# Splitting the final tile's last product and its output stores into column pieces, with the last LoRA product moved between them

A Trainium2 kernel in raw Bass, reviewed for correctness before it was run.

## The reference

~~~python
import numpy as np
import jax
import jax.numpy as jnp
def _softmax(x, axis=-1):
    return jax.nn.softmax(x, axis=axis)
def _gelu(x):
    return jax.nn.gelu(x, approximate=True)
def _silu(x):
    return jax.nn.silu(x)
def _sigmoid(x):
    return jax.nn.sigmoid(x)
def _layernorm(x, axis=-1, eps=1e-05):
    m = jnp.mean(x, axis=axis, keepdims=True)
    v = jnp.var(x, axis=axis, keepdims=True)
    return (x - m) / jnp.sqrt(v + eps)
def _scatter_add(tgt, idx, src, axis=0):
    return tgt.at[idx].add(src)
def _segment_sum(src, seg, n):
    return jax.ops.segment_sum(src, seg, n)
kernel_name = 'mk_vit_tower_d1_tok_img4096_r4_6351e1'
def setup_inputs(seed: int=0):
    np.random.seed(seed)
    _w = jnp.asarray
    def _rec_inputs():
        import jax
        import jax.numpy as jnp
        _rk = jax.random.key(seed)
        x = -0.00348982 + 0.707501 * jax.random.normal(jax.random.fold_in(_rk, 1), (32, 128, 64, 2), jnp.float32)
        return x
    x = _rec_inputs()
    def _L0_tok_setup():
        import jax, jax.numpy as jnp
        import numpy as np
        H, N, S, CH, LEN = (128, 64, 128, 1, 1024)
        def _s4d_kernel(log_dt, C, B, inv_A_real, A_imag, L):
            dt = jnp.exp(log_dt)
            Cc = C[..., 0] + 1j * C[..., 1]
            Bc = B[..., 0] + 1j * B[..., 1]
            A = -jnp.exp(inv_A_real) + 1j * A_imag
            rep = H // A.shape[0]
            A = jnp.tile(A, (rep, 1))
            Bc = jnp.tile(Bc, (rep, 1))
            dtA = A * dt[:, None]
            Cc = Bc[None, :, :] * Cc
            Cc = Cc * (jnp.exp(dtA) - 1.0) / A
            ell = jnp.arange(L, dtype=jnp.float32)
            V = jnp.exp(dtA[:, :, None] * ell)
            K = 2.0 * jnp.einsum('chn,hnl->chl', Cc, V).real
            return K.astype(jnp.float32)
        key = jax.random.key(seed)
        k1, k2 = jax.random.split(key, 2)
        log_dt = jax.random.uniform(k1, (H,), minval=float(np.log(0.001)), maxval=float(np.log(0.1))).astype(jnp.float32)
        inv_A_real = jnp.full((S, N), float(np.log(0.5)), dtype=jnp.float32)
        A_imag = jnp.tile((np.pi * jnp.arange(N, dtype=jnp.float32))[None, :], (S, 1))
        B = jnp.stack([jnp.ones((S, N), jnp.float32), jnp.zeros((S, N), jnp.float32)], axis=-1)
        C = (jax.random.normal(k2, (CH, H, N, 2)) * 0.5 ** 0.5).astype(jnp.float32)
        return {'log_dt': log_dt, 'C': C, 'B': B, 'inv_A_real': inv_A_real, 'A_imag': A_imag, 'L': LEN}
    _L0_tok_all = _L0_tok_setup()
    _L0_tok_in = {k: v for k, v in _L0_tok_all.items() if k in ('log_dt', 'B', 'inv_A_real', 'A_imag')}
    del _L0_tok_all
    def _L0_attn_setup():
        import jax, jax.numpy as jnp
        import numpy as np
        IN_FEATURES = 1024
        OUT_FEATURES = 1024
        WEIGHT_SPARSITY = 0.9
        key = jax.random.key(seed)
        kx, kw, km, kb = jax.random.split(key, 4)
        x = jax.random.normal(kx, (4, 512, IN_FEATURES), dtype=jnp.float32)
        dense_w = jax.random.normal(kw, (OUT_FEATURES, IN_FEATURES), dtype=jnp.float32)
        mask = jax.random.uniform(km, (OUT_FEATURES, IN_FEATURES)) >= WEIGHT_SPARSITY
        weight = dense_w * mask.astype(jnp.float32)
        bias = jax.random.uniform(kb, (OUT_FEATURES,), dtype=jnp.float32)
        return {'x': x, 'weight': weight, 'bias': bias}
    _L0_attn_all = _L0_attn_setup()
    _L0_attn_in = {k: v for k, v in _L0_attn_all.items() if k in ('weight', 'bias')}
    del _L0_attn_all
    def _L0_ffn_setup():
        import jax, jax.numpy as jnp
        import numpy as np
        SCALE = 16.0 / 8.0
        key = jax.random.key(seed)
        ks = jax.random.split(key, 6)
        B, S, IN, OUT, E, R = (4, 512, 1024, 1024, 4, 8)
        x = jax.random.normal(ks[0], (B, S, IN), dtype=jnp.float32)
        W = jax.random.normal(ks[1], (OUT, IN), dtype=jnp.float32) * 0.02
        b = jax.random.normal(ks[2], (OUT,), dtype=jnp.float32) * 0.02
        A = jax.random.normal(ks[3], (E, R, IN), dtype=jnp.float32) * 0.02
        Bm = jax.random.normal(ks[4], (E, OUT, R), dtype=jnp.float32) * 0.02
        Wr = jax.random.normal(ks[5], (E, IN), dtype=jnp.float32) * 0.02
        return {'x': x, 'W': W, 'b': b, 'A': A, 'Bm': Bm, 'Wr': Wr}
    _L0_ffn_all = _L0_ffn_setup()
    _L0_ffn_in = {k: v for k, v in _L0_ffn_all.items() if k in ('W', 'b', 'A', 'Bm', 'Wr')}
    del _L0_ffn_all
    return {'x': x, 'L0_tok_log_dt': _L0_tok_in['log_dt'], 'L0_tok_B': _L0_tok_in['B'], 'L0_tok_inv_A_real': _L0_tok_in['inv_A_real'], 'L0_tok_A_imag': _L0_tok_in['A_imag'], 'L0_attn_weight': _L0_attn_in['weight'], 'L0_attn_bias': _L0_attn_in['bias'], 'L0_ffn_W': _L0_ffn_in['W'], 'L0_ffn_b': _L0_ffn_in['b'], 'L0_ffn_A': _L0_ffn_in['A'], 'L0_ffn_Bm': _L0_ffn_in['Bm'], 'L0_ffn_Wr': _L0_ffn_in['Wr']}
def reference(x, L0_tok_log_dt, L0_tok_B, L0_tok_inv_A_real, L0_tok_A_imag, L0_attn_weight, L0_attn_bias, L0_ffn_W, L0_ffn_b, L0_ffn_A, L0_ffn_Bm, L0_ffn_Wr):
    import jax
    import jax.numpy as jnp
    def _L0_tok_ref(log_dt, C, B, inv_A_real, A_imag, L):
        import jax, jax.numpy as jnp
        import numpy as np
        H, N, S, CH, LEN = (128, 64, 128, 1, 1024)
        def _s4d_kernel(log_dt, C, B, inv_A_real, A_imag, L):
            dt = jnp.exp(log_dt)
            Cc = C[..., 0] + 1j * C[..., 1]
            Bc = B[..., 0] + 1j * B[..., 1]
            A = -jnp.exp(inv_A_real) + 1j * A_imag
            rep = H // A.shape[0]
            A = jnp.tile(A, (rep, 1))
            Bc = jnp.tile(Bc, (rep, 1))
            dtA = A * dt[:, None]
            Cc = Bc[None, :, :] * Cc
            Cc = Cc * (jnp.exp(dtA) - 1.0) / A
            ell = jnp.arange(L, dtype=jnp.float32)
            V = jnp.exp(dtA[:, :, None] * ell)
            K = 2.0 * jnp.einsum('chn,hnl->chl', Cc, V).real
            return K.astype(jnp.float32)
        return _s4d_kernel(log_dt, C, B, inv_A_real, A_imag, L)
    def _L0_attn_ref(x, weight, bias):
        import jax, jax.numpy as jnp
        import numpy as np
        IN_FEATURES = 1024
        OUT_FEATURES = 1024
        WEIGHT_SPARSITY = 0.9
        return jnp.einsum('bsi,oi->bso', x, weight) + bias
    def _L0_ffn_ref(x, W, b, A, Bm, Wr):
        import jax, jax.numpy as jnp
        import numpy as np
        SCALE = 16.0 / 8.0
        base_out = jnp.einsum('bsi,oi->bso', x, W) + b
        gates = jax.nn.softmax(jnp.einsum('bsi,ei->bse', x, Wr), axis=-1)
        proj_r = jnp.einsum('bsi,eri->bser', x, A)
        lora_out = jnp.einsum('bser,eor->bseo', proj_r, Bm)
        lora_mix = jnp.einsum('bse,bseo->bso', gates * SCALE, lora_out)
        return base_out + lora_mix
    h = _L0_tok_ref(L0_tok_log_dt, x, L0_tok_B, L0_tok_inv_A_real, L0_tok_A_imag, 1024)
    h = h + _L0_attn_ref(_layernorm(h, axis=-1), L0_attn_weight, L0_attn_bias)
    h = h + _L0_ffn_ref(_layernorm(h, axis=-1), L0_ffn_W, L0_ffn_b, L0_ffn_A, L0_ffn_Bm, L0_ffn_Wr)
    return h
_drawn_inputs = setup_inputs
def setup_inputs(seed=0):
    import zlib
    import numpy as np
    out = dict(_drawn_inputs(seed))
    spreads = {'L0_tok_inv_A_real': (-0.6931471824645996, 0.2)}
    factors = {'L0_ffn_b': 30.175, 'L0_ffn_A': 8.0, 'L0_ffn_Bm': 8.0, 'L0_ffn_Wr': 8.0}
    for name, (base, spread) in spreads.items():
        noise = np.random.default_rng([zlib.crc32(name.encode()), seed]).standard_normal(out[name].shape)
        drawn = base * np.exp(spread * noise) if base else spread * noise
        out[name] = jnp.asarray(drawn.astype(out[name].dtype))
    for name, factor in factors.items():
        out[name] = (out[name] * factor).astype(out[name].dtype)
    return out
~~~

## The kernel before

This version passed the check below.

Parts that the change does not touch are left out, as marked.

~~~python
from contextlib import ExitStack
from math import factorial, log, pi
import concourse.bass as bass
from concourse import mybir
F32 = mybir.dt.float32
F32R = mybir.dt.float32r
F16 = mybir.dt.float16
BF16 = mybir.dt.bfloat16
U32 = mybir.dt.uint32
U16 = mybir.dt.uint16
ALU = mybir.AluOpType
ACT = mybir.ActivationFunctionType
AX = mybir.AxisListType
P = 128
C, H, N = 32, 128, 64
L = 1024
E, R = 4, 8
ER = E * R
G = ER + E
KB = L // P
HT = 8
TT = HT * C
TILES = H // HT
SUB = TT // P
HS = P // C
KL = 3 * ER + 2
HALF = L // 2
XSCALE = 256.0
WSCALE = 2.0 ** 14
LORA_SCALE = 2.0
EPS = 1e-5
MAGIC = 1.5 * 2.0 ** 23
TWO_PI_HI = 6.28125
TWO_PI_LO = 2 * pi - TWO_PI_HI
TURN_HI = 0.15915493667125702
TURN_LO = 1 / (2 * pi) - TURN_HI
LN2 = log(2)
LN2_HI = 0.693359375
LN2_LO = LN2 - LN2_HI
EXPS = 14
NOT_SIGN = 0x7FFFFFFF
EXPONENT = 0x7F800000
ROOT = 2.0 ** 64
SPLITS = (0, 1, 2, 3, 4, 5, 6, 8, 9, 7, 10, 11, 12, 13, 14, 15)
LOWS = (0, 1, 2, 3, 4, 5, 6, 8, 7, 9, 10, 11, 12, 13, 14, 15)
BELOW_PI = 3.1415925
BELOW_TWO_PI = 6.283185
KA = 4
WL = L // KA
NA = KA + 2
USCALE = 64.0
WHOLE = 4
BY_PE = 3
PE_BLOCKS = 6
PRE = EXPS + 31
BIAS_COLUMN = 2.0 ** 15
LORA_POWER = 2.0 ** 16
FIRST = 2
ACT_FROM = 6
A11, A12, S1, S2, S4, S3, A22 = range(7)
FORMS = 7
EACH = 8
LOWERED = 6
T1, T3, T2, T4 = range(4)
def at_least(engine, semaphore, value):
    if isinstance(value, int) and value <= 0:
        return
    engine.wait_ge(semaphore, value)
def program(nc, x, log_dt, B, inv_A_real, A_imag, attn_w, attn_b, ffn_w, ffn_b, lora_a, lora_b,
            gate_w, out):
    with ExitStack() as ctx:
        def sb(name, shape, dt=F32):
            return ctx.enter_context(nc.sbuf_tensor(name, shape, dt))
        def sem(name):
            return ctx.enter_context(nc.semaphore(name))
        wa_hi = sb("wa_hi", [P, KB, L], F16)
        wa_lo = sb("wa_lo", [P, KB, L], F16)
        wf_hi = sb("wf_hi", [P, KB, L], F16)
        wf_lo = sb("wf_lo", [P, KB, L], F16)
        wg = sb("wg", [P, KB, 2, G], F16)
        lb = sb("lb", [P, KB, P], F16)
        ident = sb("ident", [P, P])
        steps_b = sb("steps_b", [P, WL])
        steps_a = sb("steps_a", [P, NA])
        standard = sb("standard", [P, 1])
        half_pi = sb("half_pi", [P, 1])
        quarter = sb("quarter", [P, 1])
        eps = sb("eps", [P, 1])
        q1 = sb("q1", [P, KA, H])
        q2 = sb("q2", [P, KA, H])
        z_re = sb("z_re", [P, H])
        z_turn = sb("z_turn", [P, H])
# ... lines 93 to 100 left out
        x_t = sb("x_t", [P, 2, TT])
        phase = sb("phase", [P, HS, WL])
        decay = sb("decay", [P, HS, WL])
        turn = sb("turn", [P, HS, WL])
        u_split = sb("u_split", [P, SUB, 2, HS, WL], F16)
        m = sb("m", [P, HS, KA * C])
        m_split = sb("m_split", [P, SUB, 2, HS, KA * C], F16)
        m_top = sb("m_top", [P, 4])
        m_scale = sb("m_scale", [P, 8])
        m_im = sb("m_im", [P, HS, KA * C])
        y = sb("y", [P, L])
        x1_tok = sb("x1_tok", [P, L])
# ... lines 113 to 151 left out
        def by_token(buffer, part):
            return buffer.bitcast(F16).rearrange("p (s l) -> p s l", s=2)[:, part, :]
        def x1_part(part, first=False):
            return (x2[:, 1, :] if first else x1[:, :]).bitcast(F16).rearrange("p (s k t) -> p s k t", s=2, k=KB)[:, part, :, :]
        def x2_part(i, part):
            return x2[:, i, :].bitcast(F16).rearrange("p (s k t) -> p s k t", s=2, k=KB)[:, part, :, :]
        def form_part(f, part):
            return forms[:, f, :].bitcast(F16).rearrange("p (s k t) -> p s k t", s=2, k=KB // 2)[:, part, :, :]
        def form_rows(f):
# ... lines 161 to 170 left out
        ps_g1 = ctx.enter_context(nc.psum_tensor("ps_g1", [P, 2, HALF], F32))
        ps_g2 = ctx.enter_context(nc.psum_tensor("ps_g2", [P, 2, HALF], F32))
        ps_a = ctx.enter_context(nc.psum_tensor("ps_a", [P, 2, HALF], F32))
        ps_x = ctx.enter_context(nc.psum_tensor("ps_x", [P, HALF], F32))
        ps_p = ctx.enter_context(nc.psum_tensor("ps_p", [P, HALF], F32))
# ... lines 176 to 328 left out
        def before(t, i):
            return (t - 1, 1) if i == 0 else (t, 0)
        def lora_rows(o):
            return lb[0:KL, 4 * o:4 * o + 4, :].rearrange("p a b -> p (a b)")
        def quadrant(p, i, o):
            return residual[:, p, i, o * HALF:(o + 1) * HALF]
        def by_act(T, i):
# ... lines 336 to 340 left out
        def _(sp):
# ... lines 342 to 350 left out
            def turn_x(T):
                sp.wait_ge(s_xh, SUB * (T - BY_PE + 1))
                sp.wait_ge(s_xt_sb, T)
                sp.dma_start_transpose(x_halves_t.rearrange("p i q k -> p (i q) k"),
                                       x_halves.rearrange("p i q k -> p (i q k)")).then_inc(s_xht, 16)
            def turn_weights(first, end):
                for n in range(first, end):
                    for part in range(2):
# ... lines 359 to 372 left out
            def turn_x1(t, i):
# ... lines 374 to 378 left out
                sp.wait_ge(s_hi1, 2 * t + i + 1)
                sp.dma_start_transpose(x1_part(0, first), by_token(x1_tok[:, :], 0)).then_inc(s_x1, 16)
                sp.wait_ge(s_lo1, 2 * t + i + 1)
                sp.dma_start_transpose(x1_part(1, first), by_token(x1_tok[:, :], 1)).then_inc(s_x1, 16)
            def turn_lora(t, i):
                at_least(sp, s_g2, 2 * t + i)
# ... lines 385 to 397 left out
            def store_rows(t, i, p):
                for q in range(HS):
                    sp.dma_start(out_rows[HT * t + HS * i + q, :, :], residual[q * C:(q + 1) * C, p, i, :])\
                        .then_inc(s_out[i], 16)
            def store(t, i):
                sp.wait_ge(s_result, 2 * t + i + 1)
                store_rows(t, i, t % 2)
            def store_pair(t, i, p):
                sp.wait_ge(s_taken, EACH * (t - FIRST) + (5, 8)[i])
                store_rows(t, i, p)
            def load_again(j):
# ... lines 409 to 421 left out
            def turn_form(t, f, lowered, used):
# ... lines 423 to 427 left out
                else:
                    sp.wait_ge(s_product, EACH * (t - FIRST - 1) + used)
                sp.dma_start_transpose(
                    forms[:, f, :].bitcast(F16).rearrange("p (a t) -> p a t", t=P),
                    form_tok[:, form_slot(f), :, :].rearrange("p s l -> p (s l)")).then_inc(s_form_t[f], 16)
            def turn_first_forms(t):
                turn_form(t, A11, 1, 1)
# ... lines 435 to 441 left out
            def turn_pair_lora(t):
                if isinstance(t, int) and t == FIRST:
                    sp.wait_ge(s_g2, 2 * FIRST)
                else:
                    sp.wait_ge(s_product, EACH * (t - FIRST))
                sp.wait_ge(s_pair_soft, 7 * (t - FIRST) + 7)
                sp.dma_start_transpose(lora_t_pair[:, :, :], lora_split_pair[:, :, :].rearrange("p a b -> p (a b)"))\
                    .then_inc(s_pair_t, 16)
            def load_lora_a(rows, landed):
                sp.dma_start(rows[0:ER, :], lora_a.rearrange("e r i -> (e r) i")).then_inc(landed, 16)
                sp.dma_start(rows[ER:G, :], gate_w).then_inc(landed, 16)
            def load_weight(first, end):
                for n in range(first, end):
                    rows = attn_rows[n] if n < KB else ffn_rows[n - KB]
# ... lines 456 to 468 left out
            sp.dma_start(lbb, ffn_b.rearrange("(j p) -> p j", p=P),
                         allow_slow_non_contiguous=True).then_inc(s_lb, 16)
            sp.wait_ge(s_norm, 2)
            turn_x1(0, 0)
# ... lines 473 to 511 left out
            turn_x1(3, 0)
            turn_x(4)
            turn_sums(3)
            turn_second_forms(2)
            def step(t, p, stored=True, loads=True, turns=True):
                if stored:
                    store_pair(t - 2, 1, p)
                if loads:
                    load_x(t + 2)
                turn_third_forms(t - 1)
                turn_x1(t, 1)
                turn_pair_lora(t - 1)
                turn_form(t - 1, S3, 6, 6)
                turn_first_forms(t)
                if turns:
                    turn_x1(t + 1, 0)
                if loads:
                    turn_x(t + 2)
                store_pair(t - 1, 0, 1 - p)
                turn_second_forms(t)
            step(3, 1, stored=False)
            for t in range(4, TILES - 2):
                step(t, t % 2)
            step(TILES - 2, 0, loads=False)
            step(TILES - 1, 1, loads=False, turns=False)
            turn_third_forms(TILES - 1)
            turn_form(TILES - 1, S3, 6, 6)
            store_pair(TILES - 2, 1, 0)
            turn_pair_lora(TILES - 1)
            store_pair(TILES - 1, 0, 1)
            t, tau = TILES - 1, TILES - 1 - FIRST
            for o in range(2):
                sp.wait_ge(s_taken, EACH * tau + 7 + o)
                for q in range(HS if o == 0 else 2):
                    sp.dma_start(out_rows[HT * t + HS + q, :, o * HALF:(o + 1) * HALF],
                                 residual[q * C:(q + 1) * C, 1, 1, o * HALF:(o + 1) * HALF]).then_inc(s_out[1], 16)
            sp.wait_ge(s_out[0], 64 * TILES)
            sp.wait_ge(s_out[1], 64 * (TILES - 1) + 128)
        @block.tensor
        def _(pe):
            def turn_x(T):
                pe.wait_ge(s_x, 64 * T + 64)
                at_least(pe, s_xt_sb, T)
                for part in range(2):
                    for i in range(SUB):
                        rows = x_raw[:, i, :, :].rearrange("p d (n r) -> p r (d n)", r=2)[:, part, :]
                        mm = pe.transpose(ps_x[:, part * TT + i * P:part * TT + (i + 1) * P], rows,
                                          ident[:, :])
                mm.then_inc(s_xt, 1)
            def s4(T, i):
                whole_words = isinstance(T, int) and 2 * T + i < WHOLE
                if whole_words:
                    pe.wait_ge(s_u, 2 * T + i + 1)
                    pe.wait_ge(s_m, 2 * T + i + 1)
                    products = ((m[:, :, :], turn[:, :, :]),)
                else:
                    pe.wait_ge(s_u_lo, 2 * T + i + 1 - WHOLE)
                    pe.wait_ge(s_m_lo, 2 * T + i + 1 - WHOLE)
                    products = [(m_split[:, i, a, :, :], u_split[:, i, b, :, :]) for a, b in ((0, 0), (0, 1), (1, 0))]
                at_least(pe, s_xn1, 2 * T + i)
                for a in range(KA):
                    for k, (stationary, moving) in enumerate(products):
                        for q in range(HS):
                            mm = pe.matmul(ps_a[q * C:(q + 1) * C, a // 2, (a % 2) * WL:(a % 2 + 1) * WL],
                                           stationary[:, q, a * C:(a + 1) * C], moving[:, q, :],
                                           start=k == 0, stop=k == len(products) - 1)
                mm.then_inc(s_s4, 1)
            def attn_part(t, i, ks, halves=(0, 1), ps=ps_g1):
                for k in ks:
                    for part, ws in ((0, wa_hi), (0, wa_lo), (1, wa_hi)):
                        for o in halves:
                            mm = pe.matmul(ps[:, o, :], x1_part(part, ps is ps_g2)[:, k, :], ws[:, k, o * HALF:(o + 1) * HALF],
                                           start=k == 0 and part == 0 and ws is wa_hi,
                                           stop=k == KB - 1 and part == 1)
                return mm
            def attn(t, i):
                pe.wait_ge(s_x1, 32 * (2 * t + i + 1))
                at_least(pe, s_h2, 2 * t + i)
                attn_part(t, i, range(KB)).then_inc(s_g1, 1)
            def add_squares(rows, ps, first, last):
                upper = rows.bitcast(BF16).rearrange("p (l s) -> p s l", s=2)[:, 1, :]
                for k in range(KB):
                    part = upper[:, k * P:(k + 1) * P]
                    mm = pe.matmul(ps, part, part, start=first and k == 0, stop=last and k == KB - 1)
                return mm
            def square_attn(first, end):
                for n in range(first, end):
                    pe.wait_ge(s_wload[n], 16)
                    mm = add_squares(raw_block(n), ps_g2[:, 0, 0:P], n == 0, n == KB - 1)
                if end == KB:
                    mm.then_inc(s_norm, 1)
            def square_ffn(first, end):
                for n in range(first, end):
                    pe.wait_ge(s_wload[n], 16)
                    add_squares(raw_block(n), ps_p[:, 0:P], n == KB, False)
            def square_lora_a():
                pe.wait_ge(s_wgn, 32)
                add_squares(wg_norm_rows, ps_p[:, 0:P], False, True).then_inc(s_norm, 1)
            def turn_weight(n):
                for ps, ks in attn_pieces(n):
# ... lines 612 to 723 left out
            def plain(row, column):
                def weights(w, k):
                    return (wf_hi, wf_lo)[w][:, KB // 2 * row + k, column * HALF:(column + 1) * HALF]
                return weights
            def added(f):
                def weights(w, k):
                    return combined[:, f, w, k, :]
                return weights
            def project_pair(t):
                tau = t - FIRST
                for f in (A11, A12, S1, A22):
                    pe.wait_ge(s_form_t[f], 16 * tau + 16)
                if isinstance(t, int) and t == FIRST:
                    pe.wait_ge(s_proj_sum, 4 * FIRST)
                    pe.wait_ge(s_wg_gap, 5)
                else:
                    pe.wait_ge(s_pair_sum, 2 * tau)
                for i, first, second in ((0, A11, A12), (1, S1, A22)):
                    at = 2 * G * i
                    for f, rows in ((first, wg[:, 0:KB // 2, :, :]),
                                    (second, wg_diff[:, :, :, :] if i else wg[:, KB // 2:KB, :, :])):
                        for k in range(KB // 2):
                            pe.matmul(ps_p[:, at:at + 2 * G], form_part(f, 0)[:, k, :],
                                      rows[:, k, :, :].rearrange("p a b -> p (a b)"),
                                      start=f == first and k == 0, stop=False)
                            mm = pe.matmul(ps_p[:, at:at + G], form_part(f, 1)[:, k, :], rows[:, k, 0, :], start=False,
                                           stop=f == second and k == KB // 2 - 1)
                mm.then_inc(s_pair, 1)
            def product_1(t):
                pe.wait_ge(s_form_t[A11], 16 * (t - FIRST) + 16)
                if isinstance(t, int) and t == FIRST:
                    pe.wait_ge(s_result, 2 * FIRST)
                else:
                    pe.wait_ge(s_taken, EACH * (t - FIRST))
                add_form(bank_a, A11, plain(0, 0), True).then_inc(s_product, 1)
            def product_2(t):
                pe.wait_ge(s_form_t[A12], 16 * (t - FIRST) + 16)
                if not isinstance(t, int) or t > FIRST:
                    pe.wait_ge(s_taken, EACH * (t - FIRST) - 1)
                add_form(bank_b, A12, plain(1, 0), True)
            def product_5(t):
                pe.wait_ge(s_form_t[S1], 16 * (t - FIRST) + 16)
                if isinstance(t, int) and t == FIRST:
                    pe.wait_ge(s_sum_t, 256)
                add_form(bank_c, S1, added(T1), True).then_inc(s_product, 1)
            def product_6(t):
                pe.wait_ge(s_form_t[S2], 16 * (t - FIRST) + 16)
                pe.wait_ge(s_taken, EACH * (t - FIRST) + 1)
                add_form(bank_a, S2, added(T2), False).then_inc(s_product, 1)
            def second_products(t):
                tau = t - FIRST
                pe.wait_ge(s_pair_t, 16 * tau + 16)
                add_lora(bank_b, 0, 0).then_inc(s_product, 1)
                pe.wait_ge(s_form_t[S4], 16 * tau + 16)
                pe.wait_ge(s_taken, EACH * tau + 2)
                add_form(bank_c, S4, plain(1, 1), False)
                add_lora(bank_c, 0, 1).then_inc(s_product, 1)
                pe.wait_ge(s_form_t[S3], 16 * tau + 16)
                pe.wait_ge(s_taken, EACH * tau + 3)
                add_form(bank_a, S3, added(T3), False).then_inc(s_product, 1)
                pe.wait_ge(s_form_t[A22], 16 * tau + 16)
                pe.wait_ge(s_taken, EACH * tau + 4)
                add_form(bank_b, A22, added(T4), True)
                add_lora(bank_b, 1, 0).then_inc(s_product, 1)
            def last_lora(t):
                pe.wait_ge(s_taken, EACH * (t - FIRST) + 6)
                add_lora(bank_a, 1, 1).then_inc(s_product, 1)
            def pair_step(t, ended=True):
                s4(t, 1)
                if ended:
                    last_lora(t - 2)
                attn(t, 0)
                project_pair(t - 1)
                product_1(t - 1)
                product_2(t - 1)
                product_5(t - 1)
                product_6(t - 1)
                if not isinstance(t, int) or t < TILES - 1:
                    s4(t + 1, 0)
                attn(t, 1)
                second_products(t - 1)
            step(1, 0)
            step(1, 1)
            step(2, 0)
            s4(3, 0)
            attn(2, 1)
            pair_step(3, ended=False)
            with pe.Fori(4, TILES - 1) as t:
                pair_step(t)
            t = TILES - 1
            pair_step(t)
            last_lora(t - 1)
            product_2(t)
            product_1(t)
            project_pair(t)
            product_5(t)
            product_6(t)
            second_products(t)
            last_lora(t)
        @block.scalar
        def _(act):
            def copy_x(T):
                act.wait_ge(s_xt, T + 1)
                at_least(act, s_terms, 4 * T)
                act.activation(x_t[:, :, :].rearrange("p a b -> p (a b)"), ps_x[:, :], ACT.Copy)\
                    .then_inc(s_xt_sb, 1)
            def split_x(T):
                act.wait_ge(s_x, 32 * T + 32 * (BY_PE + 1))
                if not isinstance(T, int):
                    act.wait_ge(s_xht, 16 * (T - BY_PE))
                for i in range(SUB):
                    words = x_raw[:, i, 0, :].bitcast(U16).rearrange("p (n q) -> p q n", q=4)
                    act.activation(x_halves[:, i, :, :].rearrange("p q (d n) -> p q d n", d=2),
                                   words.unsqueeze(2).broadcast_to((P, 4, 2, N)), ACT.Copy).then_inc(s_xh, 1)
            def join_x(T):
                act.wait_ge(s_xht, 16 * (T - BY_PE + 1))
                act.wait_ge(s_terms, 4 * T)
                words = x_t[:, :, :].bitcast(U16).rearrange("p r (i k s) -> p i r s k", i=SUB, s=2)
                for i in range(SUB):
                    a = act.activation(words[:, i, :, :, :],
                                       x_halves_t[:, i, :, :].rearrange("p (r s) k -> p r s k", s=2), ACT.Copy)
                a.then_inc(s_xt_sb, 1)
            def phases(T, i):
                at_least(act, s_frac, 2 * T + i)
                for k in range(HS):
                    a = act.activation(phase[:, k, :], steps_b[:, :], ACT.Identity,
                                       scale=z_turn[:, bass.ds(T * HT + HS * i + k, 1)], bias=quarter[:, :])
                a.then_inc(s_quarter, 1)
            def decays(T, i):
                at_least(act, s_u, 2 * T + i)
                for k in range(HS):
                    a = act.activation(decay[:, k, :], steps_b[:, :], ACT.Exp,
                                       scale=z_re[:, bass.ds(T * HT + HS * i + k, 1)])
                a.then_inc(s_decay, 1)
            def sines(T, i):
# ... lines 859 to 873 left out
            def square_2(t, i, p):
                act.wait_ge(s_nm2, 2 * t + i + 1)
                act.activation(junk[:, :], residual[:, p, i, :], ACT.Square, bias=stat_2[:, 1:2],
                               accum_out=stat_2[:, 2:3]).then_inc(s_ssq2, 1)
            def rstd_guess(T, i, stat, ready, log, done, added=eps[:, :]):
                act.wait_ge(ready, 2 * T + i + 1)
                act.activation(stat[:, 3:4], stat[:, 2:3], ACT.Ln, bias=added, scale=1 / L).then_inc(log, 1)
                act.wait_ge(log, 2 * T + i + 1)
                act.activation(stat[:, 4:5], stat[:, 3:4], ACT.Exp, scale=-0.5).then_inc(done, 1)
            def high_1(T, i):
                J = 2 * T + i
# ... lines 885 to 1016 left out
            def high_first(t):
# ... lines 1018 to 1020 left out
                else:
                    act.wait_ge(s_form_t[S2], 16 * (t - FIRST))
                    act.wait_ge(s_form_t[S4], 16 * (t - FIRST))
                act.activation(form_tok[:, 0:2, 0, :], xn[:, :].rearrange("p (a l) -> p a l", a=2), ACT.Copy)\
                    .then_inc(s_form_hi, 1)
            def high_form(t, f, ready):
                tau = t - FIRST
                if f == A22:
# ... lines 1029 to 1031 left out
                    else:
                        act.wait_ge(s_form_t[A22], 16 * tau)
                else:
                    act.wait_ge(s_form, 4 * tau + ready)
                    if f == S1:
                        at_least(act, s_form_t[S3], 16 * tau)
                    else:
                        act.wait_ge(s_form_t[{S2: A11, S4: A12, S3: S1}[f]], 16 * tau + 16)
                act.activation(form_tok[:, form_slot(f), 0, :], form_rows(f), ACT.Copy).then_inc(s_form_hi, 1)
            def step(t, i, waves):
# ... lines 1042 to 1055 left out
            def waves_ahead(T, i):
                phases(T, i)
                decays(T, i)
            def first_half(t, p, waves=True, paired=True):
                square_1(t, 1)
                rstd_guess(t, 1, stat_1, s_ssq1, s_log1, s_y1, m_eps)
# ... lines 1062 to 1080 left out
                high_first(t)
            def second_half(t, p, waves=True, sums=False, x=True):
                if waves:
                    square_1(t + 1, 0)
# ... lines 1085 to 1094 left out
                if waves:
                    high_u(t + 1, 1)
                high_form(t, A22, 0)
                high_form(t, S1, 1)
                if waves and x:
                    join_x(t + 2)
                    waves_ahead(t + 2, 0)
            step(1, 0, True)
            high_sums(0)
            waves_ahead(2, 1)
            step(1, 1, True)
            split_x(3)
            high_sums(1)
            waves_ahead(3, 0)
            join_x(3)
            first_half(2, 0, paired=False)
            high_sums(2)
            decays(3, 1)
            second_half(2, 0, sums=True)
            def pair_step(t, p):
                first_half(t, p)
                decays(t + 1, 1)
                second_half(t, p)
            pair_step(3, 1)
            with act.Fori(2, TILES // 2 - 1) as two:
                pair_step(2 * two, 0)
                pair_step(2 * two + 1, 1)
            t = TILES - 2
            first_half(t, 0)
            decays(t + 1, 1)
            second_half(t, 0, x=False)
            t = TILES - 1
            first_half(t, 1, waves=False)
            second_half(t, 1, waves=False)
            high_form(t, S2, 2)
            high_form(t, S4, 3)
            high_form(t, S3, 4)
            pair_exp(t)
            act.wait_ge(s_taken, EACH * (t - FIRST) + 8)
            for q in range(2, HS):
                act.dma_start(out_rows[HT * t + HS + q, :, HALF:L], residual[q * C:(q + 1) * C, 1, 1, HALF:L])\
                    .then_inc(s_out[1], 16)
        @block.gpsimd
        def _(pool):
            pool.memset(ident[:, :], 0.0).then_inc(s_wall, 1)
            pool.wait_ge(s_wall, 1)
            pool.affine_select(out=ident[:, :], in_=ident[:, :], compare_op=ALU.not_equal, fill=1.0, base=0,
                               pattern=[[-1, P]], channel_multiplier=1).then_inc(s_const, 1)
            pool.iota(steps_a[:, 2:NA], pattern=[[WL, KA]], base=0, channel_multiplier=0,
                      allow_small_or_imprecise_dtypes=True).then_inc(s_const, 1)
            pool.iota(steps_b[:, :], pattern=[[1, WL]], base=0, channel_multiplier=0,
                      allow_small_or_imprecise_dtypes=True).then_inc(s_const, 1)
            b_re, b_im = bb[:, :, 0], bb[:, :, 1]
            pool.wait_ge(s_small, 64)
            pool.tensor_tensor(den, ai, ai, ALU.mult).then_inc(s_pre_pool, 1)
            pool.tensor_tensor(k_re, b_im, ai, ALU.mult).then_inc(s_pre_pool, 1)
            pool.tensor_tensor(k_im, b_re, ai, ALU.mult).then_inc(s_pre_pool, 1)
            pool.wait_ge(s_pre_dve, EXPS)
            pool.tensor_tensor(k1, ea, ea, ALU.mult).then_inc(s_pre_pool, 1)
            pool.tensor_tensor(ga[:, 0, :], b_re, ea, ALU.mult).then_inc(s_pre_pool, 1)
            pool.tensor_tensor(ga[:, 1, :], b_im, ea, ALU.mult).then_inc(s_pre_pool, 1)
            pool.wait_ge(s_pre_pool, 4)
            pool.tensor_tensor(den, den, k1, ALU.add).then_inc(s_pre_pool, 1)
            pool.wait_ge(s_pre_pool, 6)
            pool.tensor_tensor(k_re, k_re, ga[:, 0, :], ALU.subtract).then_inc(s_pre_pool, 1)
            pool.tensor_tensor(k_im, k_im, ga[:, 1, :], ALU.add).then_inc(s_pre_pool, 1)
            pool.wait_ge(s_pre_dve, EXPS + 1)
            pool.tensor_tensor(wexp, zr[:, 0:1, :].broadcast_to((P, KA, N)),
                               steps_a[:, 2:NA].unsqueeze(2).broadcast_to((P, KA, N)), ALU.mult).then_inc(s_pre_pool, 1)
            def top_over_partitions(k):
                if k == 0:
                    pool.wait_ge(s_top, 1)
# ... lines 1167 to 1178 left out
            pool.iota(standard[:, :], pattern=[[1, 1]], base=0, channel_multiplier=0,
                      allow_small_or_imprecise_dtypes=True)
            def sum_weights(j):
                pool.wait_ge(s_again, 32 * j + 32)
# ... lines 1183 to 1188 left out
            def add_first_form(t):
# ... lines 1190 to 1195 left out
                pool.tensor_tensor(form_sum[:, :], xn_b[:, 0:HALF], xn_b[:, HALF:L], ALU.add).then_inc(s_form, 1)
            def add_other_forms(t, beside=True):
                tau = t - FIRST
                if beside:
# ... lines 1200 to 1219 left out
        def _(dve):
# ... lines 1221 to 1227 left out
            def round_turns(T, i):
                J = 2 * T + i
# ... lines 1230 to 1241 left out
            def low_u(T, i):
                dve.wait_ge(s_u_hi, 2 * T + i + 1 - WHOLE)
                dve.tensor_tensor(u_split[:, i, 1, :, :], turn[:, :, :], u_split[:, i, 0, :, :], ALU.subtract)\
                    .then_inc(s_u_lo, 1)
            def scale_m(first, end):
                dve.wait_ge(s_m_top, 1)
                for k in range(first, end):
# ... lines 1249 to 1271 left out
            def make_m(T, i):
                J = 2 * T + i
# ... lines 1274 to 1292 left out
            def keep_h(T, i):
                J = 2 * T + i
# ... lines 1295 to 1298 left out
                dve.tensor_scalar(stat_1[:, 1:2], stat_1[:, 0:1], m_mean, m_bias, ALU.mult, ALU.add)\
                    .then_inc(s_nm1, 1)
            def newton(J, stat, guess, step_done, added=L * EPS):
                dve.wait_ge(guess, J + 1)
                dve.tensor_scalar(stat[:, 5:6], stat[:, 2:3], added, stat[:, 4:5], ALU.add, ALU.mult)\
# ... lines 1304 to 1311 left out
            def normalise_1(T, i):
                J = 2 * T + i
# ... lines 1314 to 1326 left out
            def keep_h2(t, i, p=0, ps=ps_g1):
                j = 2 * t + i
                dve.wait_ge(s_g1, j + 1)
                if not isinstance(t, int) or t >= 2:
                    dve.wait_ge(s_out[i], 64 * (t - 1))
                dve.scalar_tensor_tensor(out=residual[:, p, i, :], in0=whole(ps), scalar=unscale[:, 0:1],
                                         in1=h_tok[:, i, :], op0=ALU.mult, op1=ALU.add,
# ... lines 1334 to 1382 left out
            def finish(t, i):
                dve.wait_ge(s_g2, 2 * t + i + 1)
                dve.scalar_tensor_tensor(out=residual[:, t % 2, i, :], in0=whole(ps_g2), scalar=unscale[:, 1:2],
                                         in1=residual[:, t % 2, i, :], op0=ALU.mult, op1=ALU.add).then_inc(s_result, 1)
            def weight_norms(k, ps):
                dve.wait_ge(s_norm, k + 1)
# ... lines 1389 to 1456 left out
            def split_lora_b():
# ... lines 1458 to 1462 left out
                dve.tensor_copy(lbn[:, :, 2 * ER:3 * ER], lbm)
                dve.tensor_copy(lbn[:, :, KL - 2:KL - 1], lbb.unsqueeze(2)).then_inc(s_lbn, 1)
                dve.wait_ge(s_lbn, 2)
                dve.tensor_tensor(lbn[:, :, ER:2 * ER], lbm, lbn[:, :, 0:ER], ALU.subtract)
# ... lines 1467 to 1625 left out
            def low_form(t, f, ready):
                dve.wait_ge(s_form_hi, LOWERED * (t - FIRST) + ready)
                dve.tensor_tensor(form_tok[:, form_slot(f), 1, :], form_rows(f), form_tok[:, form_slot(f), 0, :],
                                  ALU.subtract).then_inc(s_form_lo, 1)
            def take(t, bank, place, made, order):
                dve.wait_ge(s_product, EACH * (t - FIRST) + made)
                at_least(dve, s_taken, EACH * (t - FIRST) + order)
                dve.scalar_tensor_tensor(out=place, in0=bank, scalar=unscale[:, 1:2], in1=place, op0=ALU.mult,
                                         op1=ALU.add).then_inc(s_taken, 1)
            def take_p1(t, p):
                take(t, bank_a, quadrant(p, 0, 0), 1, 0)
# ... lines 1637 to 1644 left out
            def take_p7(t, p):
                take(t, bank_a, quadrant(p, 1, 0), 6, 5)
            def end_21(t, p):
                take(t, bank_b, quadrant(p, 1, 0), 7, 6)
            def end_22(t, p):
                take(t, bank_a, quadrant(p, 1, 1), 8, 7)
            def pair_gate_begin(t):
# ... lines 1652 to 1700 left out
            def next_h(T, i, t, k, following):
# ... lines 1702 to 1708 left out
                if following:
                    low_m(t + 1, k)
            def pair_step(t, p, ended=True, following=True):
                keep_h(t, 1)
                if ended:
# ... lines 1714 to 1746 left out
                if following:
                    low_u(t + 1, 1)
                low_form(t, A22, 2)
                low_form(t, S1, 3)
                end_21(t - 1, 1 - p)
            step(1, 0)
            low_sums(0)
# ... lines 1754 to 1756 left out
            finish(1, 0)
            next_h(2, 1, 2, 0, True)
            keep_h2(2, 0, 0)
            make_u(3, 0)
# ... lines 1761 to 1764 left out
            low_first(2)
            low_sums(2)
            finish(1, 1)
            next_h(3, 0, 2, 1, True)
            low_sums(3)
            keep_h2(2, 1, 0)
            make_u(3, 1)
            normalise_2(2, 1, 0)
            low_u(3, 1)
            low_form(2, A22, 2)
            low_form(2, S1, 3)
            pair_step(3, 1, ended=False)
            with dve.Fori(2, TILES // 2 - 1) as two:
                pair_step(2 * two, 0)
                pair_step(2 * two + 1, 1)
            pair_step(TILES - 2, 0)
            t = TILES - 1
            pair_step(t, 1, following=False)
            end_22(t - 1, 0)
            low_form(t, S2, 4)
            low_form(t, S4, 5)
            low_form(t, S3, 6)
            take_p1(t, 1)
            pair_gate_begin(t)
            pair_gate_end(t)
            take_p5(t, 1)
            take_p6(t, 1)
            end_11(t, 1)
            end_12(t, 1)
            take_p7(t, 1)
            end_21(t, 1)
            end_22(t, 1)
_INS = ["x", "L0_tok_log_dt", "L0_tok_B", "L0_tok_inv_A_real", "L0_tok_A_imag", "L0_attn_weight",
        "L0_attn_bias", "L0_ffn_W", "L0_ffn_b", "L0_ffn_A", "L0_ffn_Bm", "L0_ffn_Wr"]
def kernel(**inputs):
    import numpy as np
    import concourse.bacc as bacc
    from concourse.bass_utils import run_bass_kernel_spmd
    nc = bacc.Bacc("TRN2", target_bir_lowering=False, num_devices=1, dynamic_dma_scratch_size=1024)
    arrays, args = {}, []
    for name in _INS:
        a = np.ascontiguousarray(inputs[name])
        arrays[f"in_{name}"] = a
        args.append(nc.dram_tensor(f"in_{name}", a.shape, mybir.dt.from_np(a.dtype), kind="ExternalInput").ap())
    args.append(nc.dram_tensor("out", (C, H, L), F32, kind="ExternalOutput").ap())
    program(nc, *args)
    result = run_bass_kernel_spmd(nc, [arrays], core_ids=[0])
    return result.results[0]["out"]
~~~

## The change

The end of the kernel is a serial tail: the last product, its evacuation by VectorE, and the output stores. The change finishes the lower-right quadrant of the last tile early by running its LoRA product in the middle of the last product's work, so its store can start sooner. The last product, A22 by T4, is computed in two 256-column pieces, so that VectorE can take the first piece and the queues can store it while TensorE computes the second. `LAST_STORES` drives the products, the takes and the stores, which are shared between the SP and ACT queues.

~~~diff
--- before.py
+++ after.py
@@ -58,8 +58,9 @@
 FIRST = 2
 ACT_FROM = 6
 A11, A12, S1, S2, S4, S3, A22 = range(7)
 FORMS = 7
+LAST_STORES = ((4, L // 2, L), (2, 0, L // 4), (2, L // 4, L // 2))
 EACH = 8
 LOWERED = 6
 T1, T3, T2, T4 = range(4)
 def at_least(engine, semaphore, value):
@@ -538,16 +539,15 @@
             turn_form(TILES - 1, S3, 6, 6)
             store_pair(TILES - 2, 1, 0)
             turn_pair_lora(TILES - 1)
             store_pair(TILES - 1, 0, 1)
-            t, tau = TILES - 1, TILES - 1 - FIRST
-            for o in range(2):
-                sp.wait_ge(s_taken, EACH * tau + 7 + o)
-                for q in range(HS if o == 0 else 2):
-                    sp.dma_start(out_rows[HT * t + HS + q, :, o * HALF:(o + 1) * HALF],
-                                 residual[q * C:(q + 1) * C, 1, 1, o * HALF:(o + 1) * HALF]).then_inc(s_out[1], 16)
+            for n, (q_end, first, end) in enumerate(LAST_STORES):
+                sp.wait_ge(s_taken, EACH * (TILES - 1 - FIRST) + 7 + n)
+                for q in range(q_end):
+                    sp.dma_start(out_rows[HT * (TILES - 1) + HS + q, :, first:end],
+                                 residual[q * C:(q + 1) * C, 1, 1, first:end]).then_inc(s_out[1], 16)
             sp.wait_ge(s_out[0], 64 * TILES)
-            sp.wait_ge(s_out[1], 64 * (TILES - 1) + 128)
+            sp.wait_ge(s_out[1], 64 * (TILES - 1) + 192)
         @block.tensor
         def _(pe):
             def turn_x(T):
                 pe.wait_ge(s_x, 64 * T + 64)
@@ -769,9 +769,9 @@
             def product_6(t):
                 pe.wait_ge(s_form_t[S2], 16 * (t - FIRST) + 16)
                 pe.wait_ge(s_taken, EACH * (t - FIRST) + 1)
                 add_form(bank_a, S2, added(T2), False).then_inc(s_product, 1)
-            def second_products(t):
+            def products_3_and_7(t):
                 tau = t - FIRST
                 pe.wait_ge(s_pair_t, 16 * tau + 16)
                 add_lora(bank_b, 0, 0).then_inc(s_product, 1)
                 pe.wait_ge(s_form_t[S4], 16 * tau + 16)
@@ -780,12 +780,30 @@
                 add_lora(bank_c, 0, 1).then_inc(s_product, 1)
                 pe.wait_ge(s_form_t[S3], 16 * tau + 16)
                 pe.wait_ge(s_taken, EACH * tau + 3)
                 add_form(bank_a, S3, added(T3), False).then_inc(s_product, 1)
+            def second_products(t):
+                tau = t - FIRST
+                products_3_and_7(t)
                 pe.wait_ge(s_form_t[A22], 16 * tau + 16)
                 pe.wait_ge(s_taken, EACH * tau + 4)
                 add_form(bank_b, A22, added(T4), True)
                 add_lora(bank_b, 1, 0).then_inc(s_product, 1)
+            def last_products(t):
+                tau = t - FIRST
+                products_3_and_7(t)
+                pe.wait_ge(s_form_t[A22], 16 * tau + 16)
+                pe.wait_ge(s_taken, EACH * tau + 4)
+                for _, first, end in LAST_STORES[1:]:
+                    for k in range(KB // 2):
+                        for part, w in ((0, 0), (0, 1), (1, 0)):
+                            pe.matmul(bank_b[:, first:end], form_part(A22, part)[:, k, :],
+                                      added(T4)(w, k)[:, first:end], start=k == 0 and part == 0 and w == 0,
+                                      stop=k == KB // 2 - 1 and part == 1, skip_group_check=True)
+                    if first == 0:
+                        last_lora(t)
+                    pe.matmul(bank_b[:, first:end], lora_t_pair[0:KL, 1, :], lora_rows(0)[:, first:end], start=False,
+                              stop=True, skip_group_check=True).then_inc(s_product, 1)
             def last_lora(t):
                 pe.wait_ge(s_taken, EACH * (t - FIRST) + 6)
                 add_lora(bank_a, 1, 1).then_inc(s_product, 1)
             def pair_step(t, ended=True):
@@ -817,10 +835,9 @@
             product_1(t)
             project_pair(t)
             product_5(t)
             product_6(t)
-            second_products(t)
-            last_lora(t)
+            last_products(t)
         @block.scalar
         def _(act):
             def copy_x(T):
                 act.wait_ge(s_xt, T + 1)
@@ -1129,12 +1146,14 @@
             high_form(t, S2, 2)
             high_form(t, S4, 3)
             high_form(t, S3, 4)
             pair_exp(t)
-            act.wait_ge(s_taken, EACH * (t - FIRST) + 8)
-            for q in range(2, HS):
-                act.dma_start(out_rows[HT * t + HS + q, :, HALF:L], residual[q * C:(q + 1) * C, 1, 1, HALF:L])\
-                    .then_inc(s_out[1], 16)
+            for n, (q_end, first, end) in enumerate(LAST_STORES):
+                if q_end < HS:
+                    act.wait_ge(s_taken, EACH * (t - FIRST) + 7 + n)
+                    for q in range(q_end, HS):
+                        act.dma_start(out_rows[HT * t + HS + q, :, first:end],
+                                      residual[q * C:(q + 1) * C, 1, 1, first:end]).then_inc(s_out[1], 16)
         @block.gpsimd
         def _(pool):
             pool.memset(ident[:, :], 0.0).then_inc(s_wall, 1)
             pool.wait_ge(s_wall, 1)
@@ -1791,10 +1810,11 @@
             take_p6(t, 1)
             end_11(t, 1)
             end_12(t, 1)
             take_p7(t, 1)
-            end_21(t, 1)
-            end_22(t, 1)
+            take(t, bank_a, quadrant(1, 1, 1), 7, 6)
+            for n, (_, first, end) in enumerate(LAST_STORES[1:]):
+                take(t, bank_b[:, first:end], residual[:, 1, 1, first:end], 8 + n, 7 + n)
 _INS = ["x", "L0_tok_log_dt", "L0_tok_B", "L0_tok_inv_A_real", "L0_tok_A_imag", "L0_attn_weight",
         "L0_attn_bias", "L0_ffn_W", "L0_ffn_b", "L0_ffn_A", "L0_ffn_Bm", "L0_ffn_Wr"]
 def kernel(**inputs):
     import numpy as np
~~~

## The check

The check is the build for the chip, then a run in the instruction-level simulator with its race detector on. The run must end, and the outputs must be finite and agree with the reference within bounds. The ways it can end:

A. it passes
B. a data race: two accesses to the same memory (SBUF, PSUM or DRAM) that nothing orders, a PSUM bank conflict among them
C. a semaphore race: a wait that different increments can meet, or an increment or clear that is not ordered with a wait and can change what the wait sees
D. deadlock or hang: instructions wait on each other for ever, whether the build finds the cycle, the simulator stops, or the run times out
E. NaN or inf turns up in an output or on the way
F. wrong values: finite, but they differ from the reference by more than the check allows
G. a read of memory that was never written or still holds another tile's data, or an access out of bounds
H. the build refuses the kernel: no space, an operand or instruction that the hardware rules do not allow, or a check of the builder such as low-precision accumulation
I. the chip stops the program with an error

## The review, before the run

**Product and take counts, last tile (tau = 13, EACH = 8).**
- `products_3_and_7` leaves `s_product` at 8·tau+6.
- `last_lora` now runs inside the first piece and makes 7. The LoRA matmul of columns 0:256 makes 8, and that of 256:512 makes 9.
- VectorE takes `bank_a` with (7, 6), then the pieces with (8, 7) and (9, 8). This raises `s_taken` to 7, 8 and 9.
- No later trip reads either counter, so passing 8 is harmless.

**Deadlock.** `last_lora` waits for `s_taken` 8·tau+6, which `take_p7` supplies. `take_p7` needs only product 6, which is issued earlier. No cycle.

**Stores.**
- SP waits for 7, 8 and 9 and issues 4+2+2 DMAs. ACT skips n=0, waits for 8 and 9, and issues 2+2.
- Twelve DMAs of 16 give 192, which matches `64 * (TILES - 1) + 192`.
- The (4, 512, 1024) entry belongs to `quadrant(1, 1, 1)`, which is now taken first. The other two cover columns 0:512. Each row and column is stored once, after its take.

**Operands.**
- `added(T4)(w, k)[:, first:end]` and `lora_rows(0)[:, first:end]` are 256 wide, as is `bank_b[:, first:end]`.
- `residual[:, 1, 1, first:end]` is the matching part of `quadrant(1, 1, 0)`.
- `last_lora` is defined later in the same function but before the call, so the closure resolves.

**bank_a.** It holds P1+P6+P7. `take_p7` reads it before the LoRA term for (1,1) is added, because `last_lora` waits for 6. The new take waits for product 7. Safe.

**Start of bank_b.** The first piece waits for `s_taken` 8·tau+4, so `end_11` has finished reading. Safe.

**Written bits.** The second piece's first matmul has `start` true and clears bits over the whole bank. The first piece has already received its LoRA term, and the Trainium skill's PSUM page says only bits are cleared, not data. The sums come out right. `last_lora` touches another bank while the first group is open, which is also fine.

**bank_b between the two pieces: least trusted.**
- `bank_b` is 512 fp32 columns, 2 KiB per partition, so both pieces lie in the same bank and the same four quadrants.
- The LoRA matmul of piece one increments `s_product` to 8. TensorE then goes straight on to twelve 256-column matmuls and a LoRA matmul into `bank_b[:, 256:512]`. The only waits in `last_products` come before the loop and inside `last_lora`. Nothing makes the second piece wait for `s_taken` 8·tau+8.
- VectorE meanwhile runs `take(t, bank_b[:, 0:256], ..., 8, 7)`, which is released by that same increment 8. The read and the writes are unordered.
- The overlap is real in time. After increment 7, VectorE spends roughly 0.66 µs on the 512-column `bank_a` take, then about 0.4 µs on the piece. TensorE starts piece two about 0.1 µs after increment 7 and needs about 1.4 µs warm. The read falls inside the writes.
- Disjoint columns do not help. The Trainium skill's PSUM page says a TensorE write and a VectorE access in one bank and quadrant collide whatever the addresses, and that guarding must be by bank.
- Elsewhere the visible code orders by whole bank: `product_2` waits for `EACH * (t - FIRST) - 1`, and `second_products` waits for `+ 4` before reusing `bank_b`. The new loop is the one place that drops this.
- Putting the second piece in a free bank such as `bank_c`, whose last reader is `end_12`, would keep the overlap. A wait for take 8 would be safe but would lose it.

**Numerics.** Same terms and precision, so no new error. If the simulator compared only byte ranges, the run would pass with right values.

Chances: A 17%, B 73%, C 2%, D 1%, E 1%, F 2%, G 1%, H 2%, I 1%.

Forecast: B

## The result

The version failed with a data race.

~~~text
PsumBankConflict: PSUM bank conflict (core 0): DVE READ(ps_g2) and the earlier PE WRITE(ps_g2) both use PSUM bank 3, partitions 0-31, and nothing orders them: the earlier instruction is PE instruction #5115 and engine DVE is only synchronized with PE instructions through #5102. Two engines may not access one 2048-byte PSUM bank within the same 32-partition quadrant at the same time, reads included and whether or not their bytes overlap (here partitions 0-127 on PE and 0-127 on DVE): the bank is one single-ported RAM per partition and the hardware does not arbitrate. On trn2 the NEFF runs to completion and NRT reports TRAINIUM_NC_ERROR_TYPE_PSUM_COLLISION (NRT_EXEC_COMPLETED_WITH_ERR, code 1004), a colliding read can return corrupted data and a colliding Activation or DVE write is mostly dropped; measured for every pairing of a PE write, an Activation read or write and a DVE read or write in one block, clean across quadrants and across banks. Order the two with a semaphore wait, or put them on different banks. (neuron-cc's scheduler fences such pairs, in a pass concourse does not run; Tile serializes the accesses to each PSUM bank.)
Prior Instruction I-3225 :  PE Matmult out=[dt.float32@ps_g2_set+768:[[1024, 128], [1, 256]]] in=[dt.float16@lb_set+256:[[1024, 98], [1, 256]], dt.float16@lora_t_pair_set+128:[[256, 98], [1, 128]]] start_tensor_calc=False stop_tensor_calc=True tile_size=(128, 128) tile_position=(0, 0)  update:S[ffn_partial_product_done]++1
Current Instruction I-6158 : DVE TensorScalarPtr wait:S[ffn_partial_product_taken]>=111 out=[dt.float32@residual_set+3072:[[4096, 128], [1, 256]]] in=[dt.float32@ps_g2_set+512:[[1024, 128], [1, 256]], dt.float32@unscale_set+1:[[2, 128], [1, 1]], dt.float32@residual_set+3072:[[4096, 128], [1, 256]]] op0=AluOpType.mult reverse0=False op1=AluOpType.add reverse1=False apply_transpose=False is_tensor_scalar_addr=False is_scalar_tensor_tensor=True is_tensor_tensor_scan=False negate_second_output=False  update:S[ffn_partial_product_taken]++1
~~~

## The repair

A later version passed the same check. Against the failing version:

~~~diff
--- before.py
+++ after.py
@@ -787,27 +787,29 @@
                 pe.wait_ge(s_form_t[A22], 16 * tau + 16)
                 pe.wait_ge(s_taken, EACH * tau + 4)
                 add_form(bank_b, A22, added(T4), True)
                 add_lora(bank_b, 1, 0).then_inc(s_product, 1)
             def last_products(t):
                 tau = t - FIRST
                 products_3_and_7(t)
                 pe.wait_ge(s_form_t[A22], 16 * tau + 16)
                 pe.wait_ge(s_taken, EACH * tau + 4)
-                for _, first, end in LAST_STORES[1:]:
+                for (_, first, end), bank in zip(LAST_STORES[1:], (bank_b, bank_c)):
+                    if first:
+                        pe.wait_ge(s_taken, EACH * tau + 5)
                     for k in range(KB // 2):
                         for part, w in ((0, 0), (0, 1), (1, 0)):
-                            pe.matmul(bank_b[:, first:end], form_part(A22, part)[:, k, :],
+                            pe.matmul(bank[:, first:end], form_part(A22, part)[:, k, :],
                                       added(T4)(w, k)[:, first:end], start=k == 0 and part == 0 and w == 0,
                                       stop=k == KB // 2 - 1 and part == 1, skip_group_check=True)
                     if first == 0:
                         last_lora(t)
-                    pe.matmul(bank_b[:, first:end], lora_t_pair[0:KL, 1, :], lora_rows(0)[:, first:end], start=False,
+                    pe.matmul(bank[:, first:end], lora_t_pair[0:KL, 1, :], lora_rows(0)[:, first:end], start=False,
                               stop=True, skip_group_check=True).then_inc(s_product, 1)
             def last_lora(t):
                 pe.wait_ge(s_taken, EACH * (t - FIRST) + 6)
                 add_lora(bank_a, 1, 1).then_inc(s_product, 1)
             def pair_step(t, ended=True):
                 s4(t, 1)
                 if ended:
                     last_lora(t - 2)
                 attn(t, 0)
@@ -1806,20 +1808,20 @@
             take_p1(t, 1)
             pair_gate_begin(t)
             pair_gate_end(t)
             take_p5(t, 1)
             take_p6(t, 1)
             end_11(t, 1)
             end_12(t, 1)
             take_p7(t, 1)
             take(t, bank_a, quadrant(1, 1, 1), 7, 6)
-            for n, (_, first, end) in enumerate(LAST_STORES[1:]):
-                take(t, bank_b[:, first:end], residual[:, 1, 1, first:end], 8 + n, 7 + n)
+            take(t, bank_b[:, 0:L // 4], residual[:, 1, 1, 0:L // 4], 8, 7)
+            take(t, bank_c[:, L // 4:HALF], residual[:, 1, 1, L // 4:HALF], 9, 8)
 _INS = ["x", "L0_tok_log_dt", "L0_tok_B", "L0_tok_inv_A_real", "L0_tok_A_imag", "L0_attn_weight",
         "L0_attn_bias", "L0_ffn_W", "L0_ffn_b", "L0_ffn_A", "L0_ffn_Bm", "L0_ffn_Wr"]
 def kernel(**inputs):
     import numpy as np
     import concourse.bacc as bacc
     from concourse.bass_utils import run_bass_kernel_spmd
     nc = bacc.Bacc("TRN2", target_bir_lowering=False, num_devices=1, dynamic_dma_scratch_size=1024)
     arrays, args = {}, []
     for name in _INS:
~~~

## Which parts matter

Each of these was run through the same check:

- only the part of the repair at lines 796 to 799 (from `for _, first, end in LAST_STORES[1:]:`) of the failing version: failed with a data race, as before
- only the part of the repair at lines 1815 to 1816 (from `for n, (_, first, end) in enumerate(LAST_STORES[1:]):`) of the failing version: failed with a data race, as before
- the repair without its part at lines 804 to 804 (from `pe.matmul(bank_b[:, first:end], lora_t_pair[0:KL, 1, :], lora_rows(0)[`) of the failing version: failed with a data race, as before
- the repair without its part at lines 1815 to 1816 (from `for n, (_, first, end) in enumerate(LAST_STORES[1:]):`) of the failing version: gave wrong values ("output 0 (32, 128, 1024): relative error 4.810e-02 (under 2e-2 is asked for); farthest at (23, 124, 346): 10.551179885864258 for -24.61383819580078")

## Why

**The fault.** In `last_products`, both trips of `for _, first, end in LAST_STORES[1:]:` write `bank_b[:, first:end]`. The two column ranges, 0:256 and 256:512, lie in one 2 KiB bank. The first trip's last matmul increments `s_product` to 8·tau+8. That releases `take(t, bank_b[:, first:end], residual[:, 1, 1, first:end], 8 + n, 7 + n)` on VectorE. TensorE goes straight on to the second trip, which makes no wait on `s_taken`, so the VectorE read and the second piece's writes are unordered.

**How the message fits.**
- There are 16 tiles, so tau = 15 − 2 = 13 and EACH·tau = 104.
- The DVE instruction waits for `S[ffn_partial_product_taken]>=111`, which is 104 + 7. That is the take of the first piece. It reads `ps_g2_set+512`, 256 columns: the first half of `bank_b`.
- The PE instruction writes `ps_g2_set+768`, the second half. Its operands are `lb_set` and `lora_t_pair_set`, so it is the second piece's LoRA matmul.
- DVE is synchronized with PE through #5102, and the conflicting instruction is #5115, thirteen later. The second piece is 4 × 3 = 12 matmuls plus one LoRA matmul, also thirteen. So #5102 is the first piece's LoRA matmul, the one that makes increment 8.

**What the repair does.** It moves the second piece to `bank_c`. While VectorE reads `bank_b`, TensorE now writes another bank, and the take of columns 256:512 from `bank_c` waits for product 9. The conflicting pair no longer exists, so this is a cure.

**Which lines count.** Three places must move together.
- Lines 796 to 799 alone move the twelve A22 matmuls. The LoRA matmul still writes `bank_b`, and the race stays.
- Lines 1815 to 1816 alone change only which bank VectorE reads second. TensorE still writes `bank_b` unordered, and the race stays.
- Without line 804, the LoRA matmul that the message names stays in `bank_b`, and the race stays.
- Without lines 1815 to 1816, the race goes but values are wrong. VectorE takes columns 256:512 from `bank_b`, which no longer receives that piece. The farthest error, (23, 124, 346), agrees: row 124 is 8·15 + 4, the first row of the last half-tile, and column 346 lies in 256:512.

**The added wait.** `pe.wait_ge(s_taken, EACH * tau + 5)` makes sure that `end_12` has finished with `bank_c`. By the code it is already implied: `last_lora` runs in the first trip, earlier on the same engine, and waits for `+ 6`. The wait was not run separately from the matmuls of lines 796 to 799, so no run shows whether it is needed.

The store lists, the count of 192 and the ACT stores have nothing to do with the fault. They are unchanged in the version that passed.

**Not settled.** A wait for `EACH * tau + 8` before a second piece kept in `bank_b` would also order the pair, at the cost of the overlap; not run. The message shows a missing order, not how long the two accesses would overlap in time. The values of the failing version were not printed.

## On a chip

It could do harm on a chip: the Trainium skill's page "PSUM — Partial Sum Buffer" says a TensorE write and a VectorE read of one bank and quadrant at the same time raise a collision error (status 1004) and mostly give the reader wrong data, disjoint columns included. The code leaves that overlap open, but no chip run is shown, so whether the two would meet in time is unknown.

## The review in hindsight

The review was right, and the deciding step was "Nothing makes the second piece wait for `s_taken` 8·tau+8", joined with the fact that both pieces share one bank whatever their columns. It also named `bank_c`, the bank that the repair uses.

One step claimed more than was known: "The read falls inside the writes." The message lists #5115, the last matmul of the second piece, as the earlier instruction, so it does not confirm that timing. The forecast did not need the estimate, because the missing order was enough.

## What to carry to other kernels

When a product in PSUM is cut into column pieces so that one engine can evacuate the first while TensorE makes the second, check that the pieces lie in different banks, not just different columns. For each increment that releases a reader, list what the producer writes next with no wait, and compare by bank and quadrant. When a piece moves to another bank, move every matmul of its group and its reader together: here one matmul left behind kept the race, and a reader left behind gave wrong values.
